# A change to a kernel

A Trainium2 kernel in raw Bass. Each change is traced through the code before it is run; then its result is given, and at the end why.

## The inputs

From the reference program:

~~~python
kernel_name = 'mk_conv_preact_d2_conv_nhwc192_r2_d35baf'
~~~

The reference program's inputs, by name, type and shape:

~~~text
x: float32 [2, 128, 128, 96]
L0_conv_w_qkv: float32 [1, 1, 96, 288]
L0_conv_b_qkv: float32 [288]
L0_conv_w_dw: float32 [3, 3, 1, 288]
L0_conv_b_dw: float32 [288]
L0_conv_temperature: float32 [1, 4, 1, 1]
L0_conv_w_out: float32 [1, 1, 96, 96]
L0_conv_b_out: float32 [96]
~~~

## The kernel

This version passes the check below. Parts that the changes do not touch are left out, as marked.

~~~python
from contextlib import ExitStack
import concourse.bass as bass
from concourse import mybir
ALU = mybir.AluOpType
ACT = mybir.ActivationFunctionType
X = mybir.AxisListType.X
F32 = mybir.dt.float32
F16 = mybir.dt.float16
BF16 = mybir.dt.bfloat16
I32 = mybir.dt.int32
U32 = mybir.dt.uint32
P = 128
B, H, W, C = 2, 128, 128, 96
HEADS = 4
HC = C // HEADS
CV = C + 1
GN = 32
GC = C // GN
TAPS = [(dy, dx) for dy in range(3) for dx in range(3)]
WSCALE = 1024.0
PLANE = W * C
MG = 16
MC = 8
KK = 9
MR = MC * KK
HM, WM = W - 2, C - 2
ROUND = 1.5 * 2.0 ** 23
BIG = 1.0e30
TWO_ONES = 0x3C003C00
PADW = W + 2
XCR = C + 6
QROWS = 32
NQ = H // QROWS
def by_planes(d):
    return d.rearrange("y (x c) -> x y c", c=C)
class Count:
    def __init__(self, eng, sem):
        self.eng, self.sem, self.n = eng, sem, 0
    def done(self, ins):
        self.n += 1
        ins.then_inc(self.sem, 1)
        return self.n
    def then_wait(self, ins):
        self.eng.wait_ge(self.sem, self.done(ins))
def chunk_stats(nc, img, row, stats, q, groups):
    for g in groups:
        last = nc.vector.bn_stats(stats[:, g, bass.ds(q, 1), :].rearrange("p a s -> p (a s)"),
                                  img[:, bass.ds(row, QROWS), GC * g:GC * g + GC])
    return last
def group_stats_local(nc, c, stats, part, dev):
    parts = stats[:].rearrange("p g q (e s) -> p g (q e) s", s=3)
    m, v = parts[:, :, :, 1], parts[:, :, :, 2]
    c.then_wait(nc.vector.tensor_reduce(part[:, 0, :], m, X, ALU.add))
    nc.vector.tensor_reduce(part[:, 1, :], v, X, ALU.add)
    c.then_wait(nc.vector.tensor_scalar(part[:, 0, :], part[:, 0, :], 0.5 / NQ, None, ALU.mult))
    c.then_wait(nc.vector.tensor_tensor(dev[:], m, part[:, 0, :].unsqueeze(2).to_broadcast([P, GN, 2 * NQ]),
                                        ALU.subtract))
    c.then_wait(nc.vector.tensor_tensor(dev[:], dev[:], dev[:], ALU.mult))
    c.then_wait(nc.vector.tensor_reduce(part[:, 2, :], dev[:], X, ALU.add))
    c.then_wait(nc.vector.scalar_tensor_tensor(part[:, 1, :], part[:, 2, :], float(QROWS * GC // 2),
                                               part[:, 1, :], ALU.mult, ALU.add))
    c.then_wait(nc.vector.tensor_scalar(part[:, 1, :], part[:, 1, :], 1.0 / (H * GC), None, ALU.mult))
def group_stats(nc, dve, c, stats, dev, part, ps, mom, ready, summed, rooted):
    group_stats_local(nc, c, stats, part, dev)
    c.then_wait(nc.vector.tensor_copy(part[:, 3, :], part[:, 0, :]))
    dve.sem_inc(ready, 1)
    dve.wait_ge(summed, 1)
    c.then_wait(nc.vector.tensor_copy(mom[:, 0, :], ps[:, 0, :]))
    c.then_wait(nc.vector.tensor_tensor(part[:, 0, :], part[:, 0, :], mom[:, 0, :], ALU.subtract))
    c.then_wait(nc.vector.tensor_tensor(part[:, 0, :], part[:, 0, :], part[:, 0, :], ALU.mult))
    c.then_wait(nc.vector.tensor_tensor(part[:, 1, :], part[:, 1, :], part[:, 0, :], ALU.add))
    dve.sem_inc(ready, 1)
    dve.wait_ge(rooted, 1)
    c.then_wait(nc.vector.reciprocal(mom[:, 1, :], mom[:, 1, :]))
def group_stats_sums(nc, pe, k, part, ps, ready, summed):
    for step, line in ((0, 3), (1, 1)):
        pe.wait_ge(ready, step + 1)
        nc.tensor.matmul(ps[:, step, :], k["mean_ones"][:, :], part[:, line, :], start=True,
                         stop=True).then_inc(summed, 1)
def group_stats_root(nc, act, k, ps, mom, summed, rooted):
    act.wait_ge(summed, 2)
    nc.scalar.activation(mom[:, 1, :], ps[:, 1, :], ACT.Sqrt, bias=k["eps"][:, 0:1]).then_inc(rooted, 1)
STACKS = 13
def stack_weights(eng, hi, lo, wa, wb, wc, sem):
    def move(dst, src):
        eng.dma_start(dst, src).then_inc(sem, 16)
    by_dx = lambda t, lines, dx: t[lines].rearrange("p (a b) o -> p a b o", b=3)[:, :, dx, :]
    move(wa[0:C], hi[0:C])
    move(wa[C:P], hi[0:32])
    move(wb[0:C], lo[0:C])
    move(wb[C:P], hi[32:64])
    for dx in range(3):
        move(wc[32 * dx:32 * dx + 32], by_dx(hi, slice(64, C), dx))
        move(wc[C + dx:C + dx + 1], by_dx(hi, slice(C, CV), dx))
        move(wc[C + 3 + dx:C + 4 + dx], by_dx(lo, slice(C, CV), dx))
def load_image(eng, x_image, img, loaded, chunks=range(NQ)):
    for q in chunks:
        rows = slice(QROWS * q, QROWS * q + QROWS)
        eng.dma_start(img[:, rows, :], x_image.rearrange("y x c -> x y c")[:, rows, :]).then_inc(loaded[q], 16)
def prepare(nc, k, ins, x, img, img_in):
    with ExitStack() as ctx:
        sb = lambda n, s, d: ctx.enter_context(nc.sbuf_tensor(n, s, d))
        sem = lambda n: ctx.enter_context(nc.semaphore(n))
# ... lines 104 to 111 left out
        ps_wv = ctx.enter_context(nc.psum_tensor("ps_wv", [C, 2, 512], F32))
        weights_in = sem("weights_in")
        zeroed, pooled, made, rounded, turned, dve_own, split, stacked = (
            sem(n) for n in ("pre_zeroed", "pre_pooled", "pre_made", "pre_rounded", "pre_turned", "pre_dve",
                             "pre_split", "pre_stacked"))
        block = ctx.enter_context(nc.Block())
        @block.sync
        def _(sp):
# ... lines 120 to 127 left out
            for h in range(HEADS):
                sp.dma_start(k["temp"][HC * h:HC * h + HC, :],
                             ins["temperature"].rearrange("a h b c -> (a b c) h")[:, h:h + 1]
                             .to_broadcast([HC, 1])).then_inc(weights_in, 16)
            load_image(sp, x[0], img, img_in, range(NQ // 2))
            sp.wait_ge(split, 1)
            stack_weights(sp, wqk_hi, wqk_lo, k["wa"], k["wb"], k["wc"], stacked)
            load_image(sp, x[0], img, img_in, range(NQ // 2, NQ))
            sp.wait_ge(stacked, 16 * STACKS)
        @block.gpsimd
# ... lines 138 to 190 left out
        def _(act):
            act.wait_ge(made, 1)
            nc.scalar.activation(wqk_hi[:], w_full[:, :, 0:2 * C], ACT.Copy, scale=WSCALE).then_inc(rounded, 1)
        @block.tensor
        def _(pe):
            pe.wait_ge(pooled, 1)
            pe.wait_ge(made, 1)
            for t in range(KK):
                last = nc.tensor.transpose(ps_wv[:, t // 5, (t % 5) * CV:(t % 5) * CV + CV],
                                           w_full[:, t, 2 * C:3 * C], k["ident"][0:CV, 0:CV])
            last.then_inc(turned, 1)
ATT_SEMS = ("stat_ready", "stat_summed", "stat_rooted", "a_dve", "padded", "ones_made", "ones_in", "turned",
            "normed", "hi_done", "lo_done", "mom_row", "mom_col", "conv_done", "qk_hi", "qk_lo", "gram_done",
            "gram_out", "att", "att_pe", "att_act", "wf_split", "wf_in", "outs", "evac") \
    + tuple(f"img_in{q}" for q in range(NQ)) + ("rows_ready0", "rows_ready1", "parts_in0", "parts_in1")
def attention(nc, b, k, x, img, x1_dram, x1_out, sems):
    UNITS = H // 4
    PAIRS = H // 2
    MOVES = 6
    with ExitStack() as ctx:
        sb = lambda n, s, d: ctx.enter_context(nc.sbuf_tensor(f"{n}{b}", s, d))
        psum = lambda n, s: ctx.enter_context(nc.psum_tensor(f"{n}{b}", s, F32))
# ... lines 213 to 217 left out
        low = sb("low", [C, 2, 4, PADW], F16)
        part = sb("part", [P, 4, GN], F32)
        mom = sb("mom", [P, 2, GN], F32)
        mom_c = sb("mom_c", [1, 2, C], F32)
        mom_t = sb("mom_t", [C, 2], F32)
# ... lines 223 to 235 left out
        ps_g = [psum(f"ps_g{j}_", [P, 512]) for j in range(2)]
        ps_s = psum("ps_s", [P, 2, GN])
        ps_w = psum("ps_w", [P, 2, 512])
        (stat_ready, stat_summed, stat_rooted, dve_own, padded, ones_made, ones_in, turned, normed, hi_done, lo_done,
         mom_row, mom_col, conv_done, qk_hi, qk_lo, gram_done, gram_out, att, att_pe, att_act, wf_split, wf_in,
         outs, evac) = (
            sems[n] for n in ATT_SEMS[:25])
        img_in = [sems[f"img_in{q}"] for q in range(NQ)]
        rows_ready = [sems[f"rows_ready{j}"] for j in range(2)]
        parts_in = [sems[f"parts_in{j}"] for j in range(2)]
# ... lines 246 to 249 left out
        def _(sp):
            def load_rows(u, s, first=False):
                if not first:
                    sp.wait_ge(turned, u - 1)
                sp.dma_start(rows_in[:, s], xcol[:, bass.ds(u * 4, 4), :]).then_inc(rows_ready[s], 16)
            def spread(u, s):
                sp.wait_ge(lo_done, u + 1)
                rows = bass.ds(u * (4 * PADW) + PADW, 4 * PADW)
                lo = lambda c, d: low[32 * c:32 * c + 32, s].rearrange("p y x -> p (y x)")[:, d:4 * PADW]
                sp.dma_start(flat(xb[0:C])[:, rows], flat(xa[0:C])[:, rows]).then_inc(parts_in[s], 16)
                sp.dma_start(flat(xa[C:P])[:, rows], lo(0, 0)).then_inc(parts_in[s], 16)
                sp.dma_start(flat(xb[C:P])[:, rows], lo(1, 0)).then_inc(parts_in[s], 16)
                for dx in range(3):
                    sp.dma_start(flat(xc[32 * dx:32 * dx + 32])[:, bass.ds(u * (4 * PADW) + PADW, 4 * PADW - dx)],
                                 lo(2, dx)).then_inc(parts_in[s], 16)
# ... lines 265 to 279 left out
            stack_weights(sp, wf_hi, wf_lo, wfa, wfb, wfc, wf_in)
            for q in range(NQ):
                sp.wait_ge(evac, (q + 1) * (QROWS // 4))
                rows = slice(QROWS * q, QROWS * q + QROWS)
                sp.dma_start(by_planes(x1_dram)[:, rows, :], img[:, rows, :]).then_inc(x1_out, 16)
        @block.gpsimd
        def _(pool):
# ... lines 287 to 300 left out
        def _(dve):
            c = Count(dve, dve_own)
            if b == 0:
                for q in range(NQ):
                    dve.wait_ge(img_in[q], 16)
                    last = chunk_stats(nc, img, QROWS * q, k["stats"], q, range(GN))
                c.then_wait(last)
            group_stats(nc, dve, c, k["stats"], k["dev"], part, ps_s, mom, stat_ready, stat_summed, stat_rooted)
            c.then_wait(nc.vector.tensor_copy(mom_c[0:1].rearrange("p m (g j) -> p m g j", j=GC),
                                              mom[0:1].unsqueeze(3).to_broadcast([1, 2, GN, GC])))
            dve.sem_inc(mom_row, 1)
            dve.wait_ge(mom_col, 1)
            c.then_wait(nc.vector.tensor_copy(mom_t[:, :], ps[0][0:C, 0:2]))
            dve.wait_ge(padded, 1)
            def norm(u, s, first=False):
                dve.wait_ge(turned, u + 1)
                if not first:
                    dve.wait_ge(hi_done, u - 1)
                    dve.wait_ge(lo_done, u - 1)
                nc.vector.tensor_scalar(z[:, s, :], ps_w[0:C, s, :], mom_t[:, 0:1], mom_t[:, 1:2], ALU.subtract,
                                        ALU.mult).then_inc(normed, 1)
            def low_part(u, s, first=False):
                dve.wait_ge(hi_done, u + 1)
                if not first:
                    dve.wait_ge(parts_in[s], (u - s) * (8 * MOVES))
                nc.vector.tensor_tensor(low[:, s, :, 1:W + 1], z[:, s, :].rearrange("p (y x) -> p y x", x=W),
                                        xa[0:C, bass.ds(u * 4 + 1, 4), 1:W + 1], ALU.subtract
                                        ).then_inc(lo_done, 1)
            def qk_low(u, s):
                dve.wait_ge(qk_hi, u + 1)
                nc.vector.tensor_tensor(qk[:, s, :, 2 * C:4 * C],
                                        ps[s][:, 0:4 * C].rearrange("p (r o) -> p r o", r=2),
                                        qk[:, s, :, 0:2 * C], ALU.subtract).then_inc(qk_lo, 1)
# ... lines 334 to 377 left out
            def add_rows(u, s):
                dve.wait_ge(outs, u + 1)
                rows = img[:, bass.ds(u * 4, 4), :]
                nc.vector.scalar_tensor_tensor(rows, ps[s][:, 0:4 * C].rearrange("p (y c) -> p y c", c=C),
                                               1.0 / WSCALE, rows, ALU.mult, ALU.add).then_inc(evac, 1)
            if b > 0:
                for q in range(NQ):
                    dve.wait_ge(img_in[q], 16)
            PER = QROWS // 4
            for j in range(PER):
                add_rows(j, j % 2)
            with dve.Fori(1, NQ) as q:
                dve.wait_ge(evac, q * PER)
                for j in range(PER):
                    add_rows(q * PER + j, j % 2)
                    chunk_stats(nc, img, q * QROWS - QROWS, k["stats"], q - 1,
                                range(GN // PER * j, GN // PER * (j + 1)))
            dve.wait_ge(evac, UNITS)
            c.then_wait(chunk_stats(nc, img, H - QROWS, k["stats"], NQ - 1, range(GN)))
        @block.scalar
        def _(act):
            group_stats_root(nc, act, k, ps_s, mom, stat_summed, stat_rooted)
            act.wait_ge(padded, 1)
            def high(u, s):
                act.wait_ge(normed, u + 1)
                nc.scalar.activation(xa[0:C, bass.ds(u * 4 + 1, 4), 1:W + 1],
                                     z[:, s, :].rearrange("p (y x) -> p y x", x=W), ACT.Copy).then_inc(hi_done, 1)
            def qk_high(u, s, first=False):
                act.wait_ge(conv_done, u + 1)
                if not first:
                    act.wait_ge(gram_done, u - 1)
                nc.scalar.activation(qk[:, s, :, 0:2 * C], ps[s][:, 0:4 * C].rearrange("p (r o) -> p r o", r=2),
                                     ACT.Copy).then_inc(qk_hi, 1)
# ... lines 411 to 440 left out
        def _(pe):
            group_stats_sums(nc, pe, k, part, ps_s, stat_ready, stat_summed)
            pe.wait_ge(mom_row, 1)
            for j in range(2):
# ... lines 445 to 447 left out
            def turn(u, s, first=False):
                pe.wait_ge(rows_ready[s], (u - s) * 8 + 16)
                if not first:
                    pe.wait_ge(normed, u - 1)
                for r in range(4):
                    last = nc.tensor.transpose(ps_w[0:C, s, r * W:r * W + W], rows_in[:, s, r, :], k["ident"][:, :])
                last.then_inc(turned, 1)
            def conv(bank, y, rows, wa, wb, wc, n, sem_):
                for r in range(rows):
                    out = bank[:, r * n:r * n + n]
                    for t, (dy, dx) in enumerate(TAPS):
                        row = y + r + dy
                        nc.tensor.matmul(out, xa[:, row, dx:dx + W], wa[:, t, :], start=(t == 0), stop=False)
                        nc.tensor.matmul(out, xb[:, row, dx:dx + W], wb[:, t, :], start=False, stop=False)
                    for dy in range(3):
                        last = nc.tensor.matmul(out, xc[:, y + r + dy, 0:W], wc[:, dy, :],
                                                start=False, stop=(dy == 2))
                last.then_inc(sem_, 1)
            def conv_qk(u, s, first=False):
                if not first:
                    pe.wait_ge(qk_lo, u - 1)
                conv(ps[s], u * 2, 2, k["wa"], k["wb"], k["wc"], 2 * C, conv_done)
            def grams(u, s):
                pe.wait_ge(qk_lo, u + 1)
                for r in range(2):
                    q = lambda j: qk[:, s, r, j * C:j * C + C]
                    mm = lambda out, a, c_: nc.tensor.matmul(out, a, c_, start=False, stop=False,
                                                             skip_group_check=True)
                    mm(ps_g[0][0:C, 0:4 * C], q(1), qk[:, s, r, :])
                    mm(ps_g[1][0:C, 0:C], q(3), q(0))
                    last = mm(ps_g[1][0:C, C:3 * C], q(0),
                              qk[:, s, r, :].rearrange("p (a o) -> p a o", a=2)[:, :, 0:C])
                last.then_inc(gram_done, 1)
            def rows_spread(u, s):
                pe.wait_ge(parts_in[s], (u - s) * (8 * MOVES) + 16 * MOVES)
# ... lines 483 to 527 left out
            def conv_out(u, s, first=False):
                if not first:
                    pe.wait_ge(evac, u - 1)
                conv(ps[s], u * 4, 4, wfa, wfb, wfc, C, outs)
# ... lines 532 to 536 left out
def motif_grams(nc, b, k, img, f_dram, x1_out, pick_dram, att_sems):
    with ExitStack() as ctx:
        sb = lambda n, s, d: ctx.enter_context(nc.sbuf_tensor(f"{n}{b}", s, d))
        psum = lambda n, s: ctx.enter_context(nc.psum_tensor(f"{n}{b}", s, F32))
        sem = lambda n: ctx.enter_context(nc.semaphore(f"{n}{b}"))
        f = sb("f", [P, H, C], F32)
        stage = [sb(f"stage{s}_", [P, 3, MC, C], F32) for s in range(2)]
        patches = [sb(f"patches{s}_", [P, 2, C * 3 * MC], F16) for s in range(2)]
        part = sb("m_part", [P, 4, GN], F32)
        mom = sb("m_mom", [P, 2, GN], F32)
        half = sb("half", [MR, 2, MR], F32)
        g_half = sb("g_half", [MR, MG, MR], F32)
# ... lines 549 to 560 left out
        ps_t = [psum(f"ps_gt{j}_", [P, 512]) for j in range(3)]
        ps_s = psum("ps_gs", [P, 2, GN])
        (ready, summed, rooted, own, sub_done, f_done, hi_done, lo_done, f_out, main_done, half_done,
         a_done, post_pe, post_act, picks, pick_pe, pick_out) = (
            sem(n) for n in ("m_ready", "m_summed", "m_rooted", "m_dve", "m_sub", "m_f", "m_hi", "m_lo",
                             "f_out", "main_done", "half_done", "a_done", "post_pe", "post_act", "picks", "pick_pe",
                             "pick_out"))
        stage_in = [sem(f"stage_in{s}_") for s in range(2)]
        PER = 6
        Q = 4
# ... lines 571 to 577 left out
            def load(g, s, first=False):
                if not first:
                    sp.wait_ge(lo_done, g - 1)
                for ki in range(3):
                    sp.dma_start(stage[s][0:HM, ki], f[ki:ki + HM, bass.ds(g * MC, MC), :]
                                 ).then_inc(stage_in[s], 16)
# ... lines 584 to 599 left out
        def _(pool):
            for q in range(1, Q):
                r = slice(32 * q, 32 * q + 32)
                pool.wait_ge(sub_done, q + 1)
                if q == 1:
                    pool.wait_ge(f_done, 1)
                fg = f[:, r, :].rearrange("p y (g j) -> p y g j", j=GC)
                nc.gpsimd.tensor_tensor(fg, fg, mom[:, 1, :].unsqueeze(1).unsqueeze(3)
                                        .to_broadcast([P, 32, GN, GC]), ALU.mult).then_inc(f_done, 1)
        @block.scalar
        def _(act):
            group_stats_root(nc, act, k, ps_s, mom, summed, rooted)
            def high(i, s, first):
                act.wait_ge(stage_in[s], i * 48 + 48)
                if not first:
                    act.wait_ge(main_done, i * 2 + (s - 1))
                nc.scalar.activation(by_shift(patches[s], 0), stage[s][0:HM], ACT.Copy).then_inc(hi_done, 1)
            def halve(i, s, first):
                act.wait_ge(main_done, i * 2 + (s + 1))
                if not first:
                    act.wait_ge(a_done, i * 2 + (s - 1))
                nc.scalar.activation(half[:, s, :], ps_a[s][0:MR, 0:MR], ACT.Copy, scale=0.5).then_inc(half_done, 1)
            def store(q):
                act.wait_ge(f_done, q + 1)
                r = slice(32 * q, 32 * q + 32)
                act.dma_start(by_planes(f_dram)[:, r, :], f[:, r, :]).then_inc(f_out, 16)
# ... lines 626 to 639 left out
            for step, dst in enumerate((g_turn, g_all)):
                for j in range(3):
                    n = min(PER, MG - PER * j)
                    act.wait_ge(post_pe, 3 * step + j + 1)
                    nc.scalar.activation(dst[:, PER * j:PER * j + n, :],
                                         ps_t[j][0:MR, 0:n * MR].rearrange("p (g r) -> p g r", r=MR),
                                         ACT.Copy).then_inc(post_act, 1)
        @block.tensor
        def _(pe):
            group_stats_sums(nc, pe, k, part, ps_s, ready, summed)
            def grams(i, s, first):
                pe.wait_ge(lo_done, i * 2 + (s + 1))
                if not first:
                    pe.wait_ge(a_done, i * 2 + (s - 1))
                for w in range(WM):
                    cols = slice(3 * MC * w, 3 * MC * w + MR)
                    last = nc.tensor.matmul(ps_a[s][0:MR, 0:2 * MR], patches[s][0:HM, 0, cols],
                                            patches[s][0:HM, :, cols], start=(w == 0), stop=(w == WM - 1))
                last.then_inc(main_done, 1)
# ... lines 659 to 664 left out
            for g in range(MG):
                last = nc.tensor.matmul(ps_t[g // PER][0:MR, (g % PER) * MR:(g % PER) * MR + MR], g_half[:, g, :],
                                        k["order"][:, :], start=True, stop=True)
                if g % PER == PER - 1 or g == MG - 1:
                    last.then_inc(post_pe, 1)
            for g in range(MG):
                if g % PER == 0:
                    pe.wait_ge(post_act, g // PER + 1)
                out = ps_t[g // PER][0:MR, (g % PER) * MR:(g % PER) * MR + MR]
                nc.tensor.matmul(out, g_turn[:, g, :], k["order"][:, :], start=True, stop=False)
                last = nc.tensor.matmul(out, k["order"][:, :], g_turn[:, g, :], start=False, stop=True)
                if g % PER == PER - 1 or g == MG - 1:
                    last.then_inc(post_pe, 1)
            pe.wait_ge(pick_pe, 1)
# ... lines 679 to 683 left out
        def _(dve):
            c = Count(dve, own)
            group_stats(nc, dve, c, k["stats"], k["dev"], part, ps_s, mom, ready, summed, rooted)
            moment = lambda m: mom[:, m, :].unsqueeze(1).unsqueeze(3).to_broadcast([P, 32, GN, GC])
            for q in range(Q):
                r = slice(32 * q, 32 * q + 32)
# ... lines 690 to 694 left out
                    nc.vector.tensor_tensor(fg, fg, moment(1), ALU.mult).then_inc(f_done, 1)
            def low(i, s):
                dve.wait_ge(hi_done, i * 2 + (s + 1))
                nc.vector.tensor_tensor(by_shift(patches[s], 1), stage[s][0:HM], by_shift(patches[s], 0),
                                        ALU.subtract).then_inc(lo_done, 1)
            def half_gram(i, s):
                dve.wait_ge(half_done, i * 2 + (s + 1))
                nc.vector.tensor_tensor(g_half[:, bass.ds(i * 2 + s, 1), :],
                                        ps_a[s][0:MR, MR:2 * MR].unsqueeze(1), half[:, s, :].unsqueeze(1),
                                        ALU.add).then_inc(a_done, 1)
            low(0, 0)
            low(0, 1)
            with dve.Fori(0, MG // 2 - 1) as i:
                for s in range(2):
                    half_gram(i, s)
                    low(i + 1, s)
            for s in range(2):
                half_gram(MG // 2 - 1, s)
            dve.wait_ge(post_act, 6)
            c.then_wait(nc.vector.tensor_tensor(g_all[:], g_all[:], k["same_block"][:, :].unsqueeze(1)
                                                .to_broadcast([MR, MG, MR]), ALU.mult))
            c.then_wait(nc.vector.tensor_reduce(blk[:], g_all[:].rearrange("p g (j d) -> p g d j", d=MC), X,
                                                ALU.add))
            own8 = k["own"][:, :].unsqueeze(1).to_broadcast([MR, MG, MC])
            iota8 = k["iota"][0:MR, 0:MC].unsqueeze(1).to_broadcast([MR, MG, MC])
            c.then_wait(nc.vector.tensor_tensor(tmp[:], blk[:], own8, ALU.mult))
            c.then_wait(nc.vector.tensor_reduce(sqc[:, :], tmp[:], X, ALU.add))
            dve.sem_inc(pick_pe, 1)
            dve.wait_ge(post_pe, 7)
            c.then_wait(nc.vector.tensor_tensor(d2[:], ps_a[0][0:MR, 0:MG * MC].rearrange("p (g d) -> p g d", d=MC),
                                                sqc[:, :].unsqueeze(2).to_broadcast([MR, MG, MC]), ALU.add))
            c.then_wait(nc.vector.scalar_tensor_tensor(d2[:], blk[:], -2.0, d2[:], ALU.mult, ALU.add))
            c.then_wait(nc.vector.tensor_scalar(tmp[:], own8, BIG, None, ALU.mult))
            c.then_wait(nc.vector.tensor_tensor(d2[:], d2[:], tmp[:], ALU.add))
            c.then_wait(nc.vector.tensor_reduce(mn[:, :], d2[:], X, ALU.min))
            c.then_wait(nc.vector.tensor_tensor(d2[:], d2[:], mn[:, :].unsqueeze(2).to_broadcast([MR, MG, MC]),
                                                ALU.is_equal))
            c.then_wait(nc.vector.tensor_scalar(tmp[:], iota8, -float(MC), None, ALU.add))
            c.then_wait(nc.vector.tensor_tensor(tmp[:], tmp[:], d2[:], ALU.mult))
            c.then_wait(nc.vector.tensor_reduce(mn[:, :], tmp[:], X, ALU.min))
            c.then_wait(nc.vector.tensor_scalar(mn[:, :], mn[:, :], float(MC), None, ALU.add))
            dve.sem_inc(pick_pe, 1)
            dve.wait_ge(post_pe, 8)
            c.then_wait(nc.vector.tensor_copy(nnt[:, :], ps_a[1][0:MG, 0:MR]))
            u, ge, cu, ku, kui, t1, t2, cm = (sel[:, j, :] for j in range(8))
            jj = k["iota"][0:MG, 0:KK]
            c.then_wait(nc.vector.tensor_reduce(u, nnt[:, :].rearrange("p (j d) -> p j d", d=MC), X, ALU.max))
            c.then_wait(nc.vector.tensor_tensor(eq2[:, :].rearrange("p (j d) -> p j d", d=MC),
                                                nnt[:, :].rearrange("p (j d) -> p j d", d=MC),
                                                u.unsqueeze(2).to_broadcast([MG, KK, MC]), ALU.is_equal))
            c.then_wait(nc.vector.tensor_reduce(cm, eq2[:, :].rearrange("p (j d) -> p j d", d=MC), X, ALU.add))
            c.then_wait(nc.vector.tensor_tensor(t1, u, jj, ALU.subtract))
            c.then_wait(nc.vector.tensor_scalar(ge, t1, 0.0, None, ALU.is_ge))
            c.then_wait(nc.vector.tensor_scalar(t1, t1, float(KK), None, ALU.add))
            c.then_wait(nc.vector.scalar_tensor_tensor(ku, ge, -float(KK), t1, ALU.mult, ALU.add))
            c.then_wait(nc.vector.scalar_tensor_tensor(cu, ge, -1.0, jj, ALU.add, ALU.add))
            c.then_wait(nc.vector.tensor_scalar(t1, ku, 3.0, None, ALU.is_ge))
            c.then_wait(nc.vector.tensor_scalar(t2, ku, 6.0, None, ALU.is_ge))
            c.then_wait(nc.vector.tensor_tensor(kui, t1, t2, ALU.add))
            c.then_wait(nc.vector.scalar_tensor_tensor(t1, kui, float(C - 3), ku, ALU.mult, ALU.add))
            c.then_wait(nc.vector.scalar_tensor_tensor(t2, cu, float(PLANE), t1, ALU.mult, ALU.add))
            c.then_wait(nc.vector.tensor_scalar(offs[:, :], t2, k["group_base"][0:MG, :], None,
                                                ALU.add))
            dve.sem_inc(picks, 1)
            c.then_wait(nc.vector.tensor_scalar(cm, cm, 1.0 / MC, None, ALU.mult))
            dve.sem_inc(picks, 1)
def motif_terms(nc, b, k, x, f_dram, x1_dram, pick_dram, out):
    R = 16
    N = H // R
    SLOTS = 4
    NR = R + 2
    BR = 4
    PRODS, RNDS = 4, 3
    with ExitStack() as ctx:
        sb = lambda n, s, d: ctx.enter_context(nc.sbuf_tensor(f"{n}{b}", s, d))
        sem = lambda n: ctx.enter_context(nc.semaphore(f"{n}{b}"))
        near = sb("near", [P, SLOTS, NR * C], F32)
        near2 = sb("near2", [P, SLOTS, NR * C], F32)
        fc = sb("fc", [P, SLOTS, R * C], F32)
        x1c = sb("x1c", [P, SLOTS, R * C], F32)
        prod = sb("prod", [P, PRODS, R, WM], F32)
        rnd_m = sb("rnd_m", [P, 2, R, WM], F32)
        rnd = sb("rnd", [P, RNDS, R, WM], F32)
        over = sb("over", [P, 2, R, WM], BF16)
        if b + 1 < B:
            x_next = sb("x_next", [P, QROWS, C], F32)
            next_in, next_stats = sem("next_in"), sem("next_stats")
        pick = sb("pick", [P, 4], F32)
        scale = sb("scale", [P, KK], F32)
        index_f = sb("index_f", [P, 2, N], F32)
        index = sb("index", [P, 2, N], I32)
        acc = [ctx.enter_context(nc.psum_tensor(f"acc{s}_{b}", [P, R // BR, 512], F32)) for s in range(2)]
        (pick_in, own, scaled, indexed, edged, prod_v, prod_p, rm_done, rnd_done, over_done, acc_done, out_ready,
         fold) = (
            sem(n) for n in ("pick_in", "t_dve", "scaled", "indexed", "edged", "prod_v", "prod_p", "rm_done",
                             "rnd_done", "over_done", "acc_done", "out_ready", "fold"))
        stored, near_in, near2_in, fc_in, x1_in = ([sem(f"{n}{j}_") for j in range(SLOTS)]
                                                   for n in ("stored", "near_in", "near2_in", "fc_in", "x1_in"))
        moved = [sem(f"moved{s}_") for s in range(2)]
        steps = [(2 * m + s, sh) for m in range(N // 2) for sh in range(KK) for s in range(2)]
        number = {st: n for n, st in enumerate(steps)}
        on_pool = [sh in (1, 4, 7) for i, sh in steps]
        PER, LOAD_AT, STATS_AT = len(steps) // NQ, 5, 9
        after = {i: number[(i, KK - 1)] + 1 for i in range(N)}
        first_row = lambda i: max(R * i - 2, 0)
        last_row = lambda i: min(R * i + R - 1, HM - 1)
        def product_made(eng, n):
            eng.wait_ge(prod_p if on_pool[n] else prod_v, sum(p == on_pool[n] for p in on_pool[:n + 1]))
        def product_inputs(eng, n):
            i, sh = steps[n]
            s = i % SLOTS
            if sh == 0:
                eng.wait_ge(near_in[s], 16 * (i // SLOTS + 1))
                eng.wait_ge(fc_in[s], 16 * (i // SLOTS + 1))
                eng.wait_ge(edged, 2 if i == N - 1 else 1)
            else:
                eng.wait_ge(moved[i % 2], 16 * (8 * (i // 2) + sh))
            if n >= PRODS:
                eng.wait_ge(over_done, n - PRODS + 1)
        def product(vec, n):
            i, sh = steps[n]
            s, (dy, dx) = i % SLOTS, TAPS[sh]
            fv = fc[:, s, :].rearrange("p (r c) -> p r c", c=C)[:, :, dx:dx + WM]
            nv = near[:, s, :].rearrange("p (r c) -> p r c", c=C)[:, 2 - dy:2 - dy + R, 0:WM]
            return vec.tensor_tensor(prod[:, n % PRODS], fv, nv, ALU.mult)
        def run(i):
            a = (first_row(i) - (R * i - 2)) * C
            return slice(a, a + (last_row(i) - first_row(i)) * C + WM)
        out_p = out[b].rearrange("y x c -> y (x c)")
        block = ctx.enter_context(nc.Block())
        @block.sync
        def _(sp):
            def load_rows(dst, src, i, sem_):
                sp.dma_start(dst[:, i % SLOTS, :], src[:, R * i * C:(R * i + R) * C]).then_inc(sem_[i % SLOTS], 16)
            for j in range(2):
                for half_ in range(2):
                    sp.dma_start(pick[:, 2 * j + half_:2 * j + half_ + 1],
                                 pick_dram[b, j, half_].rearrange("g (c o) -> (g c) o", o=1)
                                 ).then_inc(pick_in, 16)
            def load_next(q):
                sp.dma_start(x_next[:], x[b + 1].rearrange("y x c -> x y c")[:, QROWS * q:QROWS * (q + 1), :]
                             ).then_inc(next_in, 16)
            def store(i):
                sp.wait_ge(out_ready, i + 1)
                sp.dma_start(out_p[:, R * i * C:(R * i + R) * C], x1c[:, i % SLOTS, :]
                             ).then_inc(stored[i % SLOTS], 16)
            for i in range(2):
                load_rows(fc, f_dram, i, fc_in)
            for n, (i, sh) in enumerate(steps):
                if sh >= 1:
                    if sh == 1:
                        sp.wait_ge(near2_in[i % SLOTS], 16 * (i // SLOTS + 1))
                    product_made(sp, n - 2)
                    sp.dma_start(near[MC - sh:P:MC, i % SLOTS, run(i)], near2[MC - sh:P:MC, i % SLOTS, run(i)]
                                 ).then_inc(moved[i % 2], 16)
                if sh == 1 and i + 2 < N:
                    if i >= 2:
                        product_made(sp, number[(i - 2, KK - 1)])
                        product_made(sp, number[(i - 2, KK - 2)])
                        if b == 1:
                            sp.wait_ge(fold, i - 1)
                    load_rows(fc, f_dram, i + 2, fc_in)
                if i >= 2 and sh == 2:
                    store(i - 2)
                if sh == 2 and i < 2:
                    load_rows(x1c, x1_dram, i, x1_in)
                if b + 1 < B and n % PER == LOAD_AT:
                    if n >= PER:
                        sp.wait_ge(next_stats, n // PER)
                    load_next(n // PER)
                if sh == 5 and i + 2 < N:
                    if i >= 2:
                        sp.wait_ge(stored[(i + 2) % SLOTS], 16 * ((i + 2) // SLOTS))
                    load_rows(x1c, x1_dram, i + 2, x1_in)
            for i in range(N - 2, N):
                store(i)
            for j in range(SLOTS):
                sp.wait_ge(stored[j], 16 * (N // SLOTS))
        @block.gpsimd
        def _(pool):
            def gather(i, second):
                s = i % SLOTS
                pool.indirect_dma_start(
                    (near2 if second else near)[:, s, run(i)], None, f_dram.rearrange("y (e o) -> (y e) o", o=1),
                    bass.IndirectOffsetOnAxis(ap=index[:, second, i:i + 1], axis=0)
                ).then_inc((near2_in if second else near_in)[s], 16)
            nc.gpsimd.memset(near[:, 0, 0:2 * C], 0.0).then_inc(edged, 1)
            pool.wait_ge(indexed, 1)
            for second in range(2):
                gather(0, second)
                gather(1, second)
            for n, (i, sh) in enumerate(steps):
                if sh == 2 and i + 2 < N:
                    if i >= 2:
                        product_made(pool, number[(i - 2, KK - 1)])
                        product_made(pool, number[(i - 2, KK - 2)])
                    if i + 2 == N - 1:
                        nc.gpsimd.memset(near[:, (i + 2) % SLOTS, R * C:NR * C], 0.0).then_inc(edged, 1)
                    gather(i + 2, 0)
                    gather(i + 2, 1)
                if on_pool[n]:
                    product_inputs(pool, n)
                    product(nc.gpsimd, n).then_inc(prod_p, 1)
        @block.vector
        def _(dve):
            c = Count(dve, own)
            dve.wait_ge(pick_in, 64)
            for i in range(N):
                last = nc.vector.tensor_scalar(index_f[:, :, i], pick[:, 0:2], float(first_row(i) * C), None,
                                               ALU.add)
            c.then_wait(last)
            nc.vector.tensor_copy(index[:], index_f[:]).then_inc(indexed, 1)
            nc.vector.tensor_scalar(scale[:, :], k["second_block"][:, :], pick[:, 3:4], None, ALU.mult)
            c.then_wait(nc.vector.tensor_scalar(k["first_part"][:, :], k["second_block"][:, :], -1.0, 1.0, ALU.mult,
                                                ALU.add))
            nc.vector.scalar_tensor_tensor(scale[:, :], k["first_part"][:, :], pick[:, 2:3], scale[:, :],
                                           ALU.mult, ALU.add).then_inc(scaled, 1)
            dve.wait_ge(scaled, 1)
            def overshoot(n):
                sh = steps[n][1]
                dve.wait_ge(rnd_done, n + 1)
                if n >= 2:
                    dve.wait_ge(acc_done, n - 1)
                nc.vector.scalar_tensor_tensor(over[:, n % 2], prod[:, n % PRODS], scale[:, sh:sh + 1],
                                               rnd[:, n % RNDS], ALU.mult, ALU.is_lt).then_inc(over_done, 1)
            def finish(i):
                dve.wait_ge(acc_done, after[i])
                dve.wait_ge(x1_in[i % SLOTS], 16 * (i // SLOTS + 1))
                if b == 1:
                    dve.wait_ge(fold, i + 1)
                v = x1c[:, i % SLOTS, :].rearrange("p (m c) -> p m c", c=BR * C)
                nc.vector.tensor_tensor(v, v, acc[i % 2][:, :, 0:BR * C], ALU.add).then_inc(out_ready, 1)
            def own_patches(i):
                s = i % SLOTS
                dve.wait_ge(fc_in[s], 16 * (i // SLOTS + 1))
                dve.wait_ge(x1_in[s], 16 * (i // SLOTS + 1))
                fv = fc[:, s, :].rearrange("p (r c) -> p r c", c=C)
                xv = x1c[:, s, :].rearrange("p (r c) -> p r c", c=C)
                top, end = (2 if i == 0 else 0), (R - 2 if i == N - 1 else R)
                rows = [(slice(top, end), 3.0)]
                rows += [(slice(r, r + 1), r + 1.0) for r in range(top)]
                rows += [(slice(r, r + 1), float(R - r)) for r in range(end, R)]
                for r, in_rows in rows:
                    for cols, in_cols in ((slice(2, C - 2), 3.0), (slice(0, C, C - 1), 1.0),
                                          (slice(1, C - 1, C - 3), 2.0)):
                        last = nc.vector.scalar_tensor_tensor(xv[:, r, cols], fv[:, r, cols], in_rows * in_cols,
                                                              xv[:, r, cols], ALU.mult, ALU.add)
                last.then_inc(fold, 1)
            def stats_share(n):
                q = n // PER
                part, parts = n % PER - STATS_AT, PER - STATS_AT
                if part == 0:
                    dve.wait_ge(next_in, 16 * (q + 1))
                if part >= 0:
                    groups = range(GN * part // parts, GN * (part + 1) // parts)
                    last = chunk_stats(nc, x_next, 0, k["stats"], q, groups)
                    if groups[-1] == GN - 1:
                        last.then_inc(next_stats, 1)
            LAG = 2
            for n in range(len(steps) + LAG):
                if n < len(steps) and not on_pool[n]:
                    product_inputs(dve, n)
                    product(nc.vector, n).then_inc(prod_v, 1)
                if n >= LAG:
                    overshoot(n - LAG)
                    i, sh = steps[n - LAG]
                    if i >= 2 and sh == 0:
                        finish(i - 2)
                    if b == 1 and sh == 3:
                        own_patches(i)
                if b + 1 < B and n < len(steps):
                    stats_share(n)
            finish(N - 2)
            finish(N - 1)
            if b + 1 < B:
                dve.wait_ge(next_stats, NQ)
        @block.scalar
        def _(act):
            act.wait_ge(scaled, 1)
            for n, (i, sh) in enumerate(steps):
                product_made(act, n)
                if n >= 2:
                    act.wait_ge(rnd_done, n - 1)
                nc.scalar.activation(rnd_m[:, n % 2], prod[:, n % PRODS], ACT.Identity,
                                     bias=k["plus_round"][:, 0:1], scale=scale[:, sh:sh + 1]).then_inc(rm_done, 1)
                act.wait_ge(rm_done, n + 1)
                if n >= RNDS:
                    act.wait_ge(acc_done, n - RNDS + 1)
                nc.scalar.activation(rnd[:, n % RNDS], rnd_m[:, n % 2], ACT.Identity,
                                     bias=k["minus_round"][:, 0:1]).then_inc(rnd_done, 1)
        @block.tensor
        def _(pe):
            for n, (i, sh) in enumerate(steps):
                dx = TAPS[sh][1]
                bank = acc[i % 2]
                if sh == 0:
                    if i >= 2:
                        pe.wait_ge(out_ready, i - 1)
                    for m in range(R // BR):
                        nc.tensor.matmul(bank[:, m, 0:BR * C], k["zeros"][:, 0:P], k["zeros"][:, 0:BR * C],
                                         start=True, stop=False, skip_group_check=True)
                o = lambda m: bank[:, m, 0:BR * C].rearrange("p (r c) -> p r c", c=C)[:, :, dx:dx + WM]
                pe.wait_ge(rnd_done, n + 1)
                for m in range(R // BR):
                    nc.tensor.matmul(o(m), k["ident"][:, :], rnd[:, n % RNDS, BR * m:BR * m + BR, :], start=False,
                                     stop=False, skip_group_check=True)
                pe.wait_ge(over_done, n + 1)
                for m in range(R // BR):
                    last = nc.tensor.matmul(o(m), k["minus_ident"][:, :], over[:, n % 2, BR * m:BR * m + BR, :],
                                            start=False, stop=(sh == KK - 1), skip_group_check=True)
                last.then_inc(acc_done, 1)
def build(nc, x, w_qkv, b_qkv, w_dw, b_dw, temperature, w_out, b_out, out):
    f_dram = [nc.dram_tensor(f"f_planes{b}", (H, PLANE), F32).ap() for b in range(B)]
    x1_dram = [nc.dram_tensor(f"x1_planes{b}", (H, PLANE), F32).ap() for b in range(B)]
    pick_dram = nc.dram_tensor("picks_dram", (B, 2, 2, MG, MC), F32).ap()
    ins = dict(w_qkv=w_qkv, b_qkv=b_qkv, w_dw=w_dw, b_dw=b_dw, temperature=temperature, w_out=w_out, b_out=b_out)
    with ExitStack() as ctx:
        sb = lambda n, s, d: ctx.enter_context(nc.sbuf_tensor(n, s, d))
        k = dict(
            ident=sb("ident", [P, P], F32), minus_ident=sb("minus_ident", [P, P], BF16),
            zeros=sb("zeros_k", [P, 4 * C], BF16), mean_ones=sb("mean_ones", [P, P], F32),
            eps=sb("eps", [P, 1], F32), plus_round=sb("plus_round", [P, 1], F32),
            minus_round=sb("minus_round", [P, 1], F32),
            same_head=sb("same_head", [C, C], F32), same_block=sb("same_block", [MR, MR], F32),
            order=sb("order", [MR, MR], F32), own=sb("own8", [MR, MC], F32), iota=sb("iota", [P, 32], F32),
            group_base=sb("group_base", [P, 1], F32), plane_f=sb("plane_f", [P, 1], F32),
            second_block=sb("second_block", [P, KK], F32), first_part=sb("first_part", [P, KK], F32),
            temp=sb("temp", [C, 1], F32), w_out=sb("w_out_s", [C, C], F32), b_out=sb("b_out_s", [CV, C], F32),
            wa=sb("wa", [P, KK, 2 * C], F16), wb=sb("wb", [P, KK, 2 * C], F16), wc=sb("wc", [XCR, 3, 2 * C], F16),
            stats=sb("stats", [P, GN, NQ, 6], F32), dev=sb("dev", [P, GN, 2 * NQ], F32),
            wv_t=sb("wv_t", [C, KK, CV], F32),
        )
        x1_out = [ctx.enter_context(nc.semaphore(f"x1_out{b}")) for b in range(B)]
        att_sems = {n: ctx.enter_context(nc.semaphore(n)) for n in ATT_SEMS}
        for b in range(B):
            with nc.sbuf_tensor(f"img{b}", [P, H, C], F32) as img:
                if b == 0:
                    prepare(nc, k, ins, x, img, [att_sems[f"img_in{q}"] for q in range(NQ)])
                attention(nc, b, k, x, img, x1_dram[b], x1_out[b], att_sems)
                motif_grams(nc, b, k, img, f_dram[b], x1_out[b], pick_dram, att_sems)
            motif_terms(nc, b, k, x, f_dram[b], x1_dram[b], pick_dram, out)
_INS = ["x", "L0_conv_w_qkv", "L0_conv_b_qkv", "L0_conv_w_dw", "L0_conv_b_dw", "L0_conv_temperature",
        "L0_conv_w_out", "L0_conv_b_out"]
def kernel(**inputs):
# ... lines 1039 to 1044 left out
    for name in _INS:
        a = np.ascontiguousarray(inputs[name])
        arrays[f"in_{name}"] = a
        args.append(nc.dram_tensor(f"in_{name}", a.shape, my.dt.from_np(a.dtype), kind="ExternalInput").ap())
    out = nc.dram_tensor("out_0", (B, H, W, C), F32, kind="ExternalOutput").ap()
# ... lines 1050 to 1053 left out
~~~

## The check

Each version is built for the chip and then run in the instruction-level simulator with its race detector on. The run must end, and the outputs must be finite and agree with the reference within bounds. A version can fail by a data race, a semaphore race, a deadlock, NaN or inf, wrong values, a read of memory that it has not written, or a refusal by the build. The simulator fills memory that was never written with NaN and refuses most reads of bytes that still belong to an earlier tile. The race detector takes semaphore waits and drains, with what follows from them, as order. Queue order serves between TensorE's matmuls and transposes, except in the row-tile case below; on another engine it does not order a compute instruction's write after an earlier compute instruction's read, whatever the distance. It also counts as data races, when nothing orders them, two engines on one PSUM bank and 32-partition quadrant, reads included; two matmuls from different row tiles of one tiling mode into one bank and quadrant; and two Pool instructions in which different Q7 cores both read or both write the same 16 partitions, the cores being counted from each operand's start partition. A wait on an engine's compute instruction covers its earlier compute instructions. Most reads of SBUF or PSUM bytes last written under another tensor's name are refused, padding included.

## Change 1, to the kernel above

~~~diff
--- before.py
+++ after.py
@@ -777,8 +777,9 @@
         rnd = sb("rnd", [P, RNDS, R, WM], F32)
         over = sb("over", [P, 2, R, WM], BF16)
         if b + 1 < B:
-            x_next = sb("x_next", [P, QROWS, C], F32)
-            next_in, next_stats = sem("next_in"), sem("next_stats")
+            x_next = sb("x_next", [P, 2 * QROWS, C], F32)
+            next_in = [sem(f"next_in{j}_") for j in range(2)]
+            next_stats = sem("next_stats")
         pick = sb("pick", [P, 4], F32)
         scale = sb("scale", [P, KK], F32)
         index_f = sb("index_f", [P, 2, N], F32)
@@ -794,7 +795,7 @@
         steps = [(2 * m + s, sh) for m in range(N // 2) for sh in range(KK) for s in range(2)]
         number = {st: n for n, st in enumerate(steps)}
         on_pool = [sh in (1, 4, 7) for i, sh in steps]
-        PER, LOAD_AT, STATS_AT = len(steps) // NQ, 5, 9
+        STATS_AT, STATS_PER = 18, 13
         after = {i: number[(i, KK - 1)] + 1 for i in range(N)}
         first_row = lambda i: max(R * i - 2, 0)
         last_row = lambda i: min(R * i + R - 1, HM - 1)
@@ -831,9 +832,14 @@
                     sp.dma_start(pick[:, 2 * j + half_:2 * j + half_ + 1],
                                  pick_dram[b, j, half_].rearrange("g (c o) -> (g c) o", o=1)
                                  ).then_inc(pick_in, 16)
-            def load_next(q):
-                sp.dma_start(x_next[:], x[b + 1].rearrange("y x c -> x y c")[:, QROWS * q:QROWS * (q + 1), :]
-                             ).then_inc(next_in, 16)
+            def load_next(q, piece):
+                rows, slot = QROWS // 4, QROWS * (q % 2)
+                if q >= 2 and piece == 0:
+                    sp.wait_ge(next_stats, q - 1)
+                sp.dma_start(x_next[:, slot + rows * piece:slot + rows * (piece + 1), :],
+                             x[b + 1].rearrange("y x c -> x y c")[:, QROWS * q + rows * piece:
+                                                                  QROWS * q + rows * (piece + 1), :]
+                             ).then_inc(next_in[q % 2], 16)
             def store(i):
                 sp.wait_ge(out_ready, i + 1)
                 sp.dma_start(out_p[:, R * i * C:(R * i + R) * C], x1c[:, i % SLOTS, :]
@@ -847,21 +853,19 @@
                     product_made(sp, n - 2)
                     sp.dma_start(near[MC - sh:P:MC, i % SLOTS, run(i)], near2[MC - sh:P:MC, i % SLOTS, run(i)]
                                  ).then_inc(moved[i % 2], 16)
-                if sh == 1 and i + 2 < N:
+                if sh == 3 and i + 2 < N:
                     if i >= 2:
                         product_made(sp, number[(i - 2, KK - 1)])
                         product_made(sp, number[(i - 2, KK - 2)])
                         if b == 1:
                             sp.wait_ge(fold, i - 1)
                     load_rows(fc, f_dram, i + 2, fc_in)
-                if i >= 2 and sh == 2:
+                if i >= 2 and sh == 1:
                     store(i - 2)
-                if sh == 2 and i < 2:
+                if sh == 1 and i < 2:
                     load_rows(x1c, x1_dram, i, x1_in)
-                if b + 1 < B and n % PER == LOAD_AT:
-                    if n >= PER:
-                        sp.wait_ge(next_stats, n // PER)
-                    load_next(n // PER)
+                if b + 1 < B and n % 4 == 3 and n // 4 < 4 * NQ:
+                    load_next(n // 16, n // 4 % 4)
                 if sh == 5 and i + 2 < N:
                     if i >= 2:
                         sp.wait_ge(stored[(i + 2) % SLOTS], 16 * ((i + 2) // SLOTS))
@@ -884,14 +888,13 @@
                 gather(0, second)
                 gather(1, second)
             for n, (i, sh) in enumerate(steps):
-                if sh == 2 and i + 2 < N:
-                    if i >= 2:
+                if sh in (2, 4) and i + 2 < N:
+                    if sh == 2 and i >= 2:
                         product_made(pool, number[(i - 2, KK - 1)])
                         product_made(pool, number[(i - 2, KK - 2)])
-                    if i + 2 == N - 1:
+                    if sh == 2 and i + 2 == N - 1:
                         nc.gpsimd.memset(near[:, (i + 2) % SLOTS, R * C:NR * C], 0.0).then_inc(edged, 1)
-                    gather(i + 2, 0)
-                    gather(i + 2, 1)
+                    gather(i + 2, sh // 2 - 1)
                 if on_pool[n]:
                     product_inputs(pool, n)
                     product(nc.gpsimd, n).then_inc(prod_p, 1)
@@ -941,14 +944,13 @@
                                                               xv[:, r, cols], ALU.mult, ALU.add)
                 last.then_inc(fold, 1)
             def stats_share(n):
-                q = n // PER
-                part, parts = n % PER - STATS_AT, PER - STATS_AT
-                if part == 0:
-                    dve.wait_ge(next_in, 16 * (q + 1))
-                if part >= 0:
-                    groups = range(GN * part // parts, GN * (part + 1) // parts)
-                    last = chunk_stats(nc, x_next, 0, k["stats"], q, groups)
-                    if groups[-1] == GN - 1:
+                q, part = (n - STATS_AT) // STATS_PER, (n - STATS_AT) % STATS_PER
+                if 0 <= q < NQ:
+                    if part == 0:
+                        dve.wait_ge(next_in[q % 2], 64 * (q // 2 + 1))
+                    groups = range(GN * part // STATS_PER, GN * (part + 1) // STATS_PER)
+                    last = chunk_stats(nc, x_next, QROWS * (q % 2), k["stats"], q, groups)
+                    if part == STATS_PER - 1:
                         last.then_inc(next_stats, 1)
             LAG = 2
             for n in range(len(steps) + LAG):
~~~

### Trace

1. Hunks in order.
 - `x_next` doubles to `[P, 2 * QROWS, C]`. `next_in` becomes two semaphores; `next_stats` stays one.
 - `PER, LOAD_AT, STATS_AT` become `STATS_AT, STATS_PER = 18, 13`.
 - `load_next(q, piece)` moves 8 rows into slot `QROWS * (q % 2)` and increments `next_in[q % 2]`. At piece 0 with q >= 2 it waits on `next_stats`.
 - On sync, the `fc` load goes from sh 1 to sh 3, and `store` and the first `x1c` loads go from sh 2 to sh 1. `load_next` runs where `n % 4 == 3`.
 - On Pool, the second gather goes from sh 2 to sh 4.
 - `stats_share` takes 13 steps per quarter from step 18, reading the slot of `q % 2`.

2. Space for b = 0 in `motif_terms`, bytes per partition.
 - The `k` tensors come to 19684, the largest being wa and wb 3456 each, wv_t 3492, stats 3072, wc 1152 and dev 1024.
 - Here: near and near2 27648 each, fc and x1c 24576 each, prod 24064, rnd_m 12032, rnd 18048, over 6016, x_next 64·96·4 = 24576, small ones 180. Sum 189364.
 - Total 209048. Rounding small tensors up to 32 bytes adds about 320. The Trainium skill's SBUF page gives about 208 KiB usable, 212992 bytes. It fits, since `img` is released before `motif_terms`.
 - One extra semaphore is little against the 256 on the core, of which some are reserved.

3. Step numbering: `steps` has 72 entries with n = 18m + 2sh + s and i = 2m + s. Pool makes the products of sh 1, 4 and 7; Vector makes the rest.

4. Fourth hunk: is data overwritten or missed by the moved loads?
 - `fc` for i+2 is issued at i, sh 3 (n = 6 for i = 0, n = 24 for i = 2, n = 43 for i = 5). Its waits still name both last products of i-2 and, for b = 1, `fold`. It is first needed at step 36 for i = 4, so it is early enough.
 - `store(0)` at n = 20 waits `out_ready` 1. Vector gives that in trip 20 through `finish(0)`, which needs `acc_done` 17 and `x1_in` (load issued at n = 2). Before it, trip 20 runs overshoot(18), needing `acc_done` 17 and `rnd_done` 19. None of these needs the sync queue past trip 20, so it closes.
 - `x1c` for i = 4 at n = 28 still waits `stored[0]` 16, and `store(0)` was issued at 20.

5. Fifth hunk: does the late `gather(i + 2, 1)` lack protection?
 - For i = 2 it is issued at Pool trip 26 into near2 slot 0. The readers were the `moved` DMAs of i = 0. Pool waited at trip 22 for product 16, which itself waited `moved[0]` at 128. Those reads are complete.
 - The sync wait `near2_in[0]` at 32 falls at n = 38, after Pool trip 26. For i = 0 the gather at trip 8 serves n = 20. This is ordered.

6. Slot reuse in `x_next`.
 - Issue trips: q0 at 3, 7, 11, 15; q1 at 19, 23, 27, 31; q2 at 35, 39, 43, 47; q3 at 51, 55, 59, 63. The index is `load_next(n // 16, n // 4 % 4)`.
 - q2 piece 0 waits `next_stats` 1, the end of q0's reads. q3 piece 0 waits `next_stats` 2. Pieces 1 to 3 follow those waits on sync.
 - Could `next_in[0]` at 64 be met by q2's increments? No: q2 is issued only after `next_stats` 1, and that comes after Vector passed 64. The value 64 needs all four DMAs in full, as the completion rule for shared counts demands.

7. Group cover: part 0 gives `range(0, 2)` and part 12 gives `range(29, 32)`. No range is empty. Rows run to 32 + 32 = 64, inside the tensor. `bn_stats` gets the same operand shape as before.

8. Stats trips: q0 18 to 30, q1 31 to 43, q2 44 to 56, q3 57 to 69. Each part 0 waits for four pieces. Does the last piece arrive without Vector's later products?
 - q0: waited at trip 18, issued at 15. It closes.
 - q1: waited at 31, last piece at sync trip 31. That trip needs `product_made(sp, 29)`, Vector's work of trip 29. Vector's own product 31 waits for `moved`, issued earlier in the same sync trip. It closes.
 - q2: Vector trip 44 waits `next_in[0]` at 128, and the last piece is at sync trip 47. Sync trip 45 needs product 43 (sh 3, Vector, already done). Trip 46 needs product 44 and trip 47 needs product 45, both sh 4 and so Pool's. Pool needs `over_done` 41 and 42, given by overshoot(40) and overshoot(41) in Vector trips 42 and 43. The `stored` waits at 46 and 47 refer to stores issued at 38 and 39. It passes, though Vector waits for three more sync trips.

9. q3: Vector trip 57 gives (57 - 18) // 13 = 3, part 0, so it executes `dve.wait_ge(next_in[q % 2], 64 * (q // 2 + 1))`, which is `next_in[1]` at 128.
 - After q1 the semaphore holds 64. The pieces at 51, 55 and 59 bring 48 more, 112.
 - Can sync reach trip 59? It needs product 57: 57 - 54 = 3, sh 1, Pool's. Its `over_done` wait is 54, given by overshoot(53) in Vector trip 55. Yes.
 - Sync trip 60 is sh 3 and executes `product_made(sp, n - 2)` for product 58. 58 - 54 = 4, sh 2, so `on_pool` is false and the wait is on `prod_v`.
 - Vector issues product 58 at the start of trip 58, behind `stats_share(57)`. It is held by the wait for 128.
 - The piece that completes 128 is issued at sync trip 63, behind the wait of trip 60.

10. Does anything else raise `prod_v` or `next_in[1]`? `prod_v` is incremented only by Vector's products, and `next_in[1]` only by `load_next` on sync. Both engines take their streams in order. So Vector waits for sync trip 63 and sync waits for Vector trip 58, whatever the DMA timing.

11. `next_stats` 2 for q3 piece 0 is delivered by Vector trip 43 while sync stands at 51, so that wait is harmless. The q3 cycle is the only one in b = 0, and b = 1 runs no prefetch.

12. Weighing: space, slot reuse, gathers, stores and group cover all hold, and no race was found ahead of the cycle. The cycle at Vector trip 57 against sync trip 60 is met on every schedule, with `next_in[1]` stuck at 112 of 128. The forecast is a deadlock during image 0's `motif_terms`.

Verdict before the run: it deadlocks (chance of passing: 3 in 100).

### Result

The version deadlocked.

~~~text
DeadlockException: Deadlock detected!
simulate(): machine quiescent with 42 timeline(s) still parked — deadlock:
  core 0 I-10350: parked on SemWait { wait: SyncWait { sync_type: semaphore, id: 175, ant_name: Some("over_done0"), wait_mode: sem_ge_imm, wait_value: Some(57), wait_reg: None }, receive_overhead_ns: 29 }
  core 0 I-8604: parked on SemWait { wait: SyncWait { sync_type: semaphore, id: 171, ant_name: Some("prod_v0"), wait_mode: sem_ge_imm, wait_value: Some(39), wait_reg: None }, receive_overhead_ns: 0 }
  core 0 I-8756: parked on SemWait { wait: SyncWait { sync_type: semaphore, id: 199, ant_name: Some("moved0_0"), wait_mode: sem_ge_imm, wait_value: Some(448), wait_reg: None }, receive_overhead_ns: 8 }
  core 0 I-9197: parked on SemWait { wait: SyncWait { sync_type: semaphore, id: 1
~~~

## Trying a fix

Step 9 found this cycle. `prod_v0` at 39 is product 58, sync's wait in trip 60; `over_done0` at 57 is step 56 on the tensor engine; `moved0_0` at 448 is Pool's product 62. The message is cut before it names `next_in[1]`, which Vector waits for.

~~~diff
--- before.py
+++ after.py
@@ -865,6 +865,6 @@
                 if sh == 1 and i < 2:
                     load_rows(x1c, x1_dram, i, x1_in)
-                if b + 1 < B and n % 4 == 3 and n // 4 < 4 * NQ:
-                    load_next(n // 16, n // 4 % 4)
+                if b + 1 < B and n % 3 == 2 and 6 <= n < 54:
+                    load_next((n - 6) // 12, (n // 3 - 2) % 4)
                 if sh == 5 and i + 2 < N:
                     if i >= 2:
~~~

The sixteen pieces go out at trips 8, 11, up to 53. Each quarter's last piece falls at 17, 29, 41 and 53, ahead of Vector's waits at 18, 31, 44 and 57. The earlier slot reuse is the new risk: trips 32 and 44 wait for statistics that end in Vector trips 30 and 43, which need no later sync trip. Space and counts do not change. A fault hidden in image 1 remains possible but unlikely. Chance of passing: 92 in 100.

The patched version passed the check.

The run confirms that the cycle of trips 57 and 60 is gone, in simulation only, since the patched version was not run on a chip. The patch cures the fault by issuing pieces every three steps from trip 8, and adds no wait. Quarter 0 starts later than trip 3, though both slots remain. The literals 6, 12 and 54 are not tied to `STATS_AT` and `STATS_PER`.

In the try, "`prod_v0` at 39 is product 58, sync's wait in trip 60" names one of two waiters: Scalar's `product_made(act, n)` for step 58 waits for the same count.

## Why change 1 failed

The deciding rule comes from the code: a cycle of semaphore waits, each behind another in program order, cannot end on any schedule. Before the change, loads and statistics shared the period `PER`, with the load at offset 5 and the wait at offset 9, so each load was issued first. The Trainium skill's page on debugging hangs lists unsatisfiable waits as a cause of a hang, so the kernel would hang on a chip too (not run).

The trace in hindsight. The forecast was right, and step 9 decided it. The lead of load over statistics, recounted, is 3, 0, -3 and -6 steps for q = 0 to 3; in the patched version it is 1, 2, 3 and 4. Step 8 was right to let q = 2 through, because products 44 and 45 are Pool's. The deadlock did not settle the race checks of steps 4 to 6. The patched version keeps the waits they rest on and passed, but it issues the pieces of step 6 at other trips.

To carry over. When prefetches and their consumer are spread over unrolled steps with different periods, compute for every quarter the issuing step of the last piece and the consumer's waiting step. Then check whether the issuing queue must first wait for something the blocked consumer makes later.
